# A change to a kernel

A Trainium2 kernel in Tile. Each change is traced through the code before it is run; then its result is given, and at the end why.

## The inputs

The reference program's inputs, by name, type and shape:

~~~text
L0_attn_x: float32 [1, 8192, 512]
L0_attn_W_in: float32 [2048, 512]
L0_attn_W_conv: float32 [1024, 1, 4]
L0_attn_W_xproj: float32 [64, 1024]
L0_attn_W_dt: float32 [1024, 32]
L0_attn_b_dt: float32 [1024]
L0_attn_A_log: float32 [1024, 16]
L0_attn_D: float32 [1024]
L0_attn_W_out: float32 [512, 1024]
L0_ffn_w_gate: float32 [1408, 512]
L0_ffn_w_up: float32 [1408, 512]
L0_ffn_w_down: float32 [512, 1408]
L0_c: float32 [1, 512]
L0_wmod: float32 [512, 3072]
~~~

## The kernel

This version passes the check below. Parts that the changes do not touch are left out, as marked.

~~~python
from contextlib import ExitStack
import concourse.bass as bass
import concourse.tile as tile
from concourse import mybir
from concourse.masks import make_identity
from concourse._compat import with_exitstack
F32 = mybir.dt.float32
U32 = mybir.dt.uint32
AF = mybir.ActivationFunctionType
ALU = mybir.AluOpType
AX = mybir.AxisListType
PSUM = bass.MemoryType.PSUM
DRAM = bass.MemoryType.DRAM
P = 128
EPS = 1e-5
BLK = 16
def _layernorm(nc, small, src, dst, mhalf):
    st = small.tile([P, 6], F32, tag="st", name="st")
    nc.vector.bn_stats(st, src)
    mv = small.tile([P, 2], F32, tag="mv", name="mv")
    nc.vector.bn_aggr(mv, st)
    ve = small.tile([P, 1], F32, tag="ve", name="ve")
    nc.vector.tensor_scalar(ve, mv[:, 1:2], EPS, None, ALU.add)
    rstd = small.tile([P, 1], F32, tag="rstd", name="rstd")
    nc.gpsimd.tensor_tensor(rstd, ve, mhalf, ALU.pow)
    nc.vector.tensor_scalar(dst, src, mv[:, 0:1], rstd, ALU.subtract, ALU.mult)
def _clamp_gate(nc, pool, out, src, mul):
    sgn = pool.tile([P, src.shape[-1]], F32, tag="sgn", name="sgn")
    nc.vector.tensor_scalar(sgn, src, 0.0, 2.0 * mul, ALU.is_ge, ALU.mult)
    mag = pool.tile([P, src.shape[-1]], F32, tag="mag", name="mag")
    nc.scalar.activation(mag, src, AF.Abs)
    nc.vector.tensor_scalar(mag, mag, 0.25, None, ALU.max)
    nc.vector.scalar_tensor_tensor(out, sgn, mul, mag, ALU.subtract, ALU.mult)
def _fp4_steps(nc, work, small, src, dst, n, slope0, first):
    nb = n // BLK
    blocks = lambda t: t.rearrange("p (b k) -> p b k", k=BLK)
    spread = lambda t: t.unsqueeze(2).to_broadcast([P, nb, BLK])
    magic = float(2**21 + 1)
    t = {}
    def scales():
        am = small.tile([P, nb], F32, tag="am", name="am")
        nc.vector.tensor_reduce(am, blocks(src), AX.X, ALU.max, apply_absolute_value=True)
        sc = t["sc"] = small.tile([P, nb], F32, tag="sc", name="sc")
        nc.vector.tensor_scalar(sc, am, 1.0 / 6.0, 1e-12, ALU.mult, ALU.max)
        rs = small.tile([P, nb], F32, tag="rs", name="rs")
        nc.vector.reciprocal(rs, sc)
        xn = t["xn"] = work.tile([P, n], F32, tag="xn", name="xn")
        first.tensor_tensor(blocks(xn), blocks(src), spread(rs), ALU.mult)
    def leads():
        a = t["a"] = work.tile([P, n], F32, tag="a", name="a")
        nc.scalar.activation(a, t["xn"], AF.Abs)
        e = t["e"] = work.tile([P, n], F32, tag="e", name="e")
        nc.scalar.activation(e, a, AF.Identity, bias=slope0, scale=2.2)
    def rounds():
        a, e, xn = t.pop("a"), t.pop("e"), t["xn"]
        nc.vector.scalar_tensor_tensor(e, a, 2.0, e, ALU.add, ALU.max)
        nc.vector.tensor_scalar(e.bitcast(U32), e.bitcast(U32), 0xFFE00000, None, ALU.bitwise_and)
        nc.vector.scalar_tensor_tensor(xn, e, magic, xn, ALU.mult, ALU.add)
        nc.vector.scalar_tensor_tensor(xn, e, -magic, xn, ALU.mult, ALU.add)
    def values():
        xn = t.pop("xn")
        to = xn if dst is None else dst
        nc.gpsimd.tensor_tensor(blocks(to), blocks(xn), spread(t.pop("sc")), ALU.mult)
        return to
    return scales, leads, rounds, values
def _fp4(*args):
    for step in _fp4_steps(*args):
        step()
# ... lines 69 to 87 left out
):
    nc = tc.nc
    L, DM = x.shape
    DI = w_outT.shape[0]
    FF = w_gate.shape[0]
    NS = a_log.shape[2]
    RK = w_dtT.shape[0]
    NK = DM // P
    ND = DI // P
    NF = FF // P
    T = 512
    NJ = T // P
    NC = L // T
    NH = 4
    DH = ND // NH
    GN = 2
    NG = NS // GN
    glob = ctx.enter_context(tc.tile_pool(name="glob", bufs=1))
    dram = ctx.enter_context(tc.tile_pool(name="dram", bufs=1, space=DRAM))
    small = ctx.enter_context(tc.tile_pool(name="small", bufs=4))
    ident = glob.tile([P, P], F32, tag="ident", name="ident")
    make_identity(nc, ident)
    mhalf = glob.tile([P, 1], F32, tag="mhalf", name="mhalf")
    nc.gpsimd.memset(mhalf, -0.5)
    slope0 = glob.tile([P, 1], F32, tag="slope0", name="slope0")
    nc.gpsimd.memset(slope0, -1.72)
    sc = glob.tile([P, NK], F32, tag="silu_c", name="silu_c")
    x1 = [dram.tile([T, DM], F32, tag=f"x1_{k}", name=f"x1_{k}") for k in range(NC)]
    wqs = {
        key: dram.tile([P, a, b], F32, tag=f"wq_{key}", name=f"wq_{key}")
        for key, a, b in (("g", NK, FF), ("u", NK, FF), ("d", NF, DM))
    }
    rows = dram.tile([2, DM], F32, tag="rows", name="rows")
    with ExitStack() as ma:
        wp = ma.enter_context(tc.tile_pool(name="wa", bufs=1))
        xp = ma.enter_context(tc.tile_pool(name="xp", bufs=3))
        xcp = ma.enter_context(tc.tile_pool(name="xcp", bufs=2 * ND + 4))
        zp = ma.enter_context(tc.tile_pool(name="zp", bufs=2))
        w_o = wp.tile([P, ND, DM], F32, tag="w_o", name="w_o")
        cw = wp.tile([P, ND, 4], F32, tag="cw", name="cw")
        bdt = wp.tile([P, ND], F32, tag="bdt", name="bdt")
        dsk = wp.tile([P, ND], F32, tag="dsk", name="dsk")
        na = wp.tile([P, ND, NS], F32, tag="na", name="na")
        state = wp.tile([P, ND, NS], F32, tag="state", name="state")
        tail = wp.tile([P, ND, 3], F32, tag="tail", name="tail")
        sa = wp.tile([P, NK], F32, tag="sa", name="sa")
        ca1 = wp.tile([P, NK], F32, tag="ca1", name="ca1")
        wi = ma.enter_context(tc.tile_pool(name="wi", bufs=1))
        w_in = wi.tile([P, NK, 2 * DI], F32, tag="w_in", name="w_in")
        w_xp = wi.tile([P, ND, RK + 2 * NS], F32, tag="w_xp", name="w_xp")
        w_dt = wi.tile([RK, DI], F32, tag="w_dt", name="w_dt")
        s1 = ma.enter_context(tc.tile_pool(name="s1", bufs=1))
        s2 = ma.enter_context(tc.tile_pool(name="s2", bufs=2))
        scr = ma.enter_context(tc.tile_pool(name="scr", bufs=2, space=DRAM))
        SLOT_S = NG * DH
        SLOT_C = NH * SLOT_S
        NSLOT = NC * SLOT_C
        hT, xcs, bcd, dbcs, deltas, dus, zs, ys, bct, xts, pend = ({} for _ in range(11))
        events = {}
        BEGIN, GAP, END = range(3)
        def at(slot, moment, fn, *args):
            events.setdefault((slot, moment), []).append((fn, args))
        def run(slot, moment):
            for fn, args in events.pop((slot, moment), ()):
                fn(*args)
        pools = {}
        def mm_tile(name):
            return pools["mm"].tile([P, T], F32, tag="mm", name=name)
        def cv_tile(name):
            return pools["cv"].tile([P, T], F32, tag="cv", name=name)
        def load_x(k, j, key):
            xt = xp.tile([P, DM], F32, tag="x", name=f"x{key}_{k}_{j}")
            nc.sync.dma_start(xt, x[k * T + j * P : k * T + (j + 1) * P, :])
            xts[key, k, j] = xt
        def norm(k, j):
            xt = xts["n", k, j]
            st = small.tile([P, 6], F32, tag="st", name="st")
            nc.vector.bn_stats(st, xt)
            mv = small.tile([P, 2], F32, tag="mv", name="mv")
            nc.vector.bn_aggr(mv, st)
            ve = small.tile([P, 1], F32, tag="ve", name="ve")
            nc.vector.tensor_scalar(ve, mv[:, 1:2], EPS, None, ALU.add)
            rstd = small.tile([P, 1], F32, tag="rstd", name="rstd")
            nc.gpsimd.tensor_tensor(rstd, ve, mhalf, ALU.pow)
            pend["mv", k, j] = mv, rstd
        def norm_x(k, j):
            xt = xts.pop(("n", k, j))
            mv, rstd = pend.pop(("mv", k, j))
            off = small.tile([P, 1], F32, tag="off", name="off")
            nc.vector.tensor_scalar(off, mv[:, 0:1], rstd, -1.0, ALU.mult, ALU.mult)
            xh = s1.tile([P, DM], F32, tag="xh", name=f"xh_{k}_{j}")
            nc.scalar.activation(xh, xt, AF.Identity, bias=off, scale=rstd)
            pend["xh", k, j] = xh
        def norm_t(k, j):
            if j == 0:
                hT[k] = s2.tile([P, NK, T], F32, tag="hT", name=f"hT_{k}")
            xh = pend.pop(("xh", k, j))
            pt = cv_tile(f"pt_{k}_{j}")
            for f in range(NK):
                nc.tensor.transpose(pt[:, f * P : (f + 1) * P], xh[:, f * P : (f + 1) * P], ident)
            pend["pt", k, j] = pt
        def norm_out(k, j):
            pt = pend.pop(("pt", k, j))
            for f in range(NK):
                nc.scalar.activation(
                    hT[k][:, f, j * P : (j + 1) * P], pt[:, f * P : (f + 1) * P],
                    AF.Identity, bias=sa[:, f : f + 1], scale=ca1[:, f : f + 1],
                )
        def in_proj(k, o, ps):
            for f in range(NK):
                nc.tensor.matmul(
                    ps, lhsT=w_in[:, f, o : o + P], rhs=hT[k][:, f, :],
                    start=(f == 0), stop=(f == NK - 1),
                )
        def conv_mm(k, d):
            v = cv_tile(f"cv_{k}_{d}")
            in_proj(k, d * P, v)
            pend["v", k, d] = v
        def conv_diag(k, d):
            taps = s1.tile([P, 4, P], F32, tag="taps", name=f"taps_{k}_{d}")
            for i in range(4):
                nc.scalar.activation(taps[:, i, :], ident, AF.Copy, scale=cw[:, d, i : i + 1])
            pend["taps", k, d] = taps
        def conv_raw(k, d):
            v = pend["v", k, d]
            raw = s2.tile([P, T + 3], F32, tag="raw", name=f"raw_{k}_{d}")
            nc.gpsimd.tensor_copy(raw[:, 0:3], tail[:, d, :])
            nc.scalar.activation(raw[:, 3 : T + 3], v, AF.Copy)
            nc.gpsimd.tensor_copy(tail[:, d, :], raw[:, T : T + 3])
            pend["raw", k, d] = raw
        def conv_taps(k, d):
            v, raw, taps = pend["v", k, d], pend["raw", k, d], pend.pop(("taps", k, d))
            for i in range(4):
                nc.tensor.matmul(
                    v, lhsT=taps[:, i, :], rhs=raw[:, i : i + T], start=(i == 0), stop=(i == 3)
                )
        def conv_act(k, d):
            nc.scalar.activation(pend["raw", k, d][:, 0:T], pend["v", k, d], AF.Tanh)
        def conv_out(k, d):
            v, raw = pend.pop(("v", k, d)), pend.pop(("raw", k, d))
            xc = xcp.tile([P, T], F32, tag="xc", name=f"xc_{k}_{d}")
            nc.vector.scalar_tensor_tensor(xc, raw[:, 0:T], 1.0, v, ALU.add, ALU.mult)
            xcs[k, d] = xc
        def x_proj(k, half):
            if half == 0:
                pend["pb", k] = mm_tile(f"pb_{k}")
            pb = pend["pb", k]
            for d in range(half * (ND // 2), (half + 1) * (ND // 2)):
                nc.tensor.matmul(
                    pb[: RK + 2 * NS, :], lhsT=w_xp[:, d, :], rhs=xcs[k, d],
                    start=(d == 0), stop=(d == ND - 1),
                )
        def x_proj_out(k):
            pb = pend.pop(("pb", k))
            dbc = s1.tile([RK + 2 * NS, T], F32, tag="dbc", name=f"dbc_{k}")
            nc.scalar.activation(dbc, pb[: RK + 2 * NS, :], AF.Copy)
            bc = scr.tile([2 * NS, T], F32, tag="bc", name=f"bc_{k}")
            nc.sync.dma_start(bc, dbc[RK:, :])
            dbcs[k], bcd[k] = dbc, bc
        def prep_mm(k, h):
            for i in range(DH):
                d = h * DH + i
                pd = mm_tile(f"pd_{k}_{d}") if i % 2 else cv_tile(f"pd_{k}_{d}")
                nc.tensor.matmul(
                    pd, lhsT=w_dt[:, d * P : (d + 1) * P], rhs=dbcs[k][:RK, :], start=True, stop=True
                )
                pend["pd", k, d] = pd
        def prep(k, h):
            delta = s2.tile([P, DH, T], F32, tag="delta", name=f"delta_{k}_{h}")
            for i in range(DH):
                d = h * DH + i
                nc.scalar.activation(
                    delta[:, i, :], pend.pop(("pd", k, d)), AF.Softplus, bias=bdt[:, d : d + 1]
                )
            deltas[k, h] = delta
        def make_du(k, h, i):
            du = pools["du"].tile([P, T], F32, tag="du", name=f"du_{k}_{h}_{i}")
            nc.gpsimd.tensor_tensor(du, deltas[k, h][:, i, :], xcs[k, h * DH + i], ALU.mult)
            dus[k, h, i] = du
        def z_mm(k, h, j):
            pz = mm_tile(f"pz_{k}_{h}_{j}").rearrange("p (b n) -> p b n", b=2)
            o = DI + h * DH * P
            for b in range(2):
                t0 = (j + b) * P
                for f in range(NK):
                    nc.tensor.matmul(
                        pz[:, b, :], lhsT=hT[k][:, f, t0 : t0 + P], rhs=w_in[:, f, o : o + DH * P],
                        start=(b == 0 and f == 0), stop=(f == NK - 1), skip_group_check=True,
                    )
            pend["z", k, h, j] = pz
        def z_act(k, h, j):
            if j == 0:
                zs[k, h] = zp.tile([P, NJ, DH * P], F32, tag="z", name=f"z_{k}_{h}")
            nc.scalar.activation(zs[k, h][:, j : j + 2, :], pend["z", k, h, j], AF.Tanh, scale=0.5)
        def z_out(k, h, j):
            z = zs[k, h][:, j : j + 2, :]
            nc.vector.scalar_tensor_tensor(z, z, 1.0, pend.pop(("z", k, h, j)), ALU.add, ALU.mult)
        def skip_act(k, d):
            dx = s1.tile([P, T], F32, tag="dx", name=f"dx_{k}_{d}")
            nc.scalar.activation(dx, xcs[k, d], AF.Copy, scale=dsk[:, d : d + 1])
            pend["dx", k, d] = dx
        def add_y(k, h, i, src, start, stop):
            y = ys[k, h]
            for j in range(NJ):
                nc.tensor.matmul(
                    y[:, j, i * P : (i + 1) * P], lhsT=src[:, j * P : (j + 1) * P], rhs=ident,
                    start=start and j % 2 == 0, stop=stop, is_transpose=True, skip_group_check=True,
                )
        def skip(k, d):
            h, i = divmod(d, DH)
            add_y(k, h, i, pend.pop(("dx", k, d)), False, False)
        def gate(k, h, j):
            z = zs[k, h][:, j : j + 2, :]
            nc.vector.tensor_tensor(z, z, ys[k, h][:, j : j + 2, :], ALU.mult)
        def gate_t(k, h, i):
            pg = mm_tile(f"pgt_{k}_{h}_{i}")
            for j in range(NJ):
                nc.tensor.transpose(
                    pg[:, j * P : (j + 1) * P], zs[k, h][:, j, i * P : (i + 1) * P], ident
                )
            pend["pg", k, h, i] = pg
        def gate_out(k, h, i):
            nc.scalar.activation(xcs[k, h * DH + i], pend.pop(("pg", k, h, i)), AF.Copy)
        def out_mm(k, j, half):
            if half == 0:
                pend["po", k, j] = mm_tile(f"po_{k}_{j}")
            for d in range(half * (ND // 2), (half + 1) * (ND // 2)):
                nc.tensor.matmul(
                    pend["po", k, j], lhsT=xcs[k, d][:, j * P : (j + 1) * P], rhs=w_o[:, d, :],
                    start=(d == 0), stop=(d == ND - 1),
                )
        def out_add(k, j):
            xt = xts.pop(("r", k, j))
            nc.vector.tensor_tensor(xt, xt, pend.pop(("po", k, j)), ALU.add)
            nc.sync.dma_start(x1[k][j * P : (j + 1) * P, :], xt)
        def where(slot):
            k, r = divmod(slot, SLOT_C)
            h, r = divmod(r, SLOT_S)
            g, i = divmod(r, DH)
            return k, h, g, i
        def load_bc(n):
            k, h, g, _ = where(n * DH)
            for b, pool in enumerate((pools["b"], pools["c"])):
                t = pool.tile([P, GN, T], F32, tag="bc", name=f"bc{b}_{n}")
                src = bcd[k][b * NS + g * GN : b * NS + (g + 1) * GN, :]
                nc.sync.dma_start(t, src.partition_broadcast(P))
                bct[n, b] = t
        def make_db(slot):
            k, h, g, i = where(slot)
            db = pools["db"].tile([P, GN, T], F32, tag="db", name=f"db_{slot}")
            nc.gpsimd.tensor_tensor(
                db, bct[slot // DH, 0], dus[k, h, i].unsqueeze(1).to_broadcast([P, GN, T]), ALU.mult
            )
            pend["db", slot] = db
        def make_da(slot, q):
            k, h, g, i = where(slot)
            d, n = h * DH + i, g * GN + q
            da = pools["da"].tile([P, T], F32, tag="da", name=f"da_{slot}_{q}")
            nc.scalar.activation(da, deltas[k, h][:, i, :], AF.Exp, scale=na[:, d, n : n + 1])
            pend["da", slot, q] = da
        def add_up(slot, hc):
            k, h, g, i = where(slot)
            if g == 0 and i == 0:
                ys[k, h] = pools["y"].tile([P, NJ, DH * P], F32, tag="y", name=f"y_{k}_{h}")
            for q in range(GN):
                add_y(k, h, i, hc[:, q, :], g == 0 and i == 0 and q == 0, g == NG - 1 and q == GN - 1)
        def unit(slot):
# ... lines 355 to 358 left out
            to = pools["h"].tile([P, GN, T], F32, tag="hp", name=f"hp_{slot}") if far else hs
# ... lines 360 to 370 left out
            for q in range(1, GN):
                if slot + 1 < NSLOT:
                    make_da(slot + 1, q)
            run(slot, GAP)
            if slot + 2 < NSLOT:
                make_db(slot + 2)
            c_rows = bct[slot // DH, 1]
            if far:
                nc.gpsimd.tensor_tensor(to, to, c_rows, ALU.mult)
                at(slot + 2, BEGIN, add_up, slot, to)
            else:
                nc.vector.tensor_copy(carry, hs[:, :, T - 1])
                hc = pools["h"].tile([P, GN, T], F32, tag="hc", name=f"hc_{slot}")
                nc.vector.tensor_tensor(hc, hs, c_rows, ALU.mult)
                if g == 0 and i == 0:
                    at(slot + 1, BEGIN, add_up, slot, hc)
                else:
                    add_up(slot, hc)
            if i == DH - 1:
                del bct[slot // DH, 0], bct[slot // DH, 1]
            run(slot, END)
        for k in range(NC):
            b, e, n = (k - 1) * SLOT_C, k * SLOT_C, (k + 1) * SLOT_C
            for m, o in enumerate((-3, -1, 15, 21, 37, 43, 45, 47)):
                h, j = divmod(m, 2)
                at(e + o, BEGIN, z_mm, k, h, 2 * j)
                at(e + o + 1, GAP, z_act, k, h, 2 * j)
                at(e + o + 1, END, z_out, k, h, 2 * j)
            for j, o in enumerate((-10, -8, -4, -2)) if k else ():
                at(b + o - 7, BEGIN, load_x, k, j, "n")
                at(b + o - 3, GAP, norm, k, j)
                at(b + o - 2, GAP, norm_x, k, j)
                at(b + o, BEGIN, norm_t, k, j)
                at(b + o + 1, GAP, norm_out, k, j)
            for d in range(ND) if k else ():
                o = b + 6 * d + d // 2 * 2
                at(o, BEGIN, conv_mm, k, d)
                at(o + 1, GAP, conv_raw, k, d)
                at(o + 1, GAP, conv_diag, k, d)
                at(o + 3, BEGIN, conv_taps, k, d)
                at(o + 4, GAP, conv_act, k, d)
                at(o + 5, GAP, conv_out, k, d)
            if k:
                at(b + 54, BEGIN, x_proj, k, 0)
                at(b + 55, BEGIN, x_proj, k, 1)
                at(b + 56, GAP, x_proj_out, k)
            for h, o in enumerate((-6, 12, 26, 40)):
                at(e + o, BEGIN, prep_mm, k, h)
                at(e + o + 1, GAP, prep, k, h)
                r = e + h * SLOT_S
                for i in range(DH):
                    at(e + o + 2 + i, GAP, make_du, k, h, i)
                    at(r + 2 + 4 * i, GAP, skip_act, k, h * DH + i)
                    at(r + 4 + 4 * i, BEGIN, skip, k, h * DH + i)
                r += SLOT_S
                for j in range(0, NJ, 2):
                    at(r, END if j else GAP, gate, k, h, j)
                for i in range(DH):
                    at(r + 1 + 2 * i, BEGIN, gate_t, k, h, i)
                    at(r + 2 + 2 * i, GAP, gate_out, k, h, i)
            for j, o in enumerate((5, 8, 23, 29)):
                at(n + (o - 3 if k < NC - 1 or j == NJ - 1 else j - 4), BEGIN, load_x, k, j, "r")
                at(n + o, BEGIN, out_mm, k, j, 0)
                at(n + o + 1, BEGIN, out_mm, k, j, 1)
                at(n + o + 2, END, out_add, k, j)
        order = ma.enter_context(ExitStack())
        order.enter_context(tc.manual_schedule())
        with tc.tile_pool(name="modp", bufs=1, side="right") as mp, tc.tile_pool(
            name="rawp", bufs=4, side="right"
        ) as rp, tc.tile_pool(name="qp", bufs=2, side="right") as qp, tc.tile_pool(
            name="xnp", bufs=3, side="right"
        ) as xnp, tc.tile_pool(name="qsm", bufs=3, side="right") as qsm, tc.tile_pool(
            name="p1", bufs=1, space=PSUM
        ) as p1, tc.tile_pool(name="p2", bufs=2, space=PSUM) as p2, tc.tile_pool(
            name="p3", bufs=3, space=PSUM
        ) as p3:
            pools.update(mm=p2, cv=p3)
            halves = {}
            def on(h, fn, *args):
                halves.setdefault(h, []).append((fn, args))
            class Work:
                @staticmethod
                def tile(shape, dtype, tag, name):
                    full = (xnp if tag == "xn" else qp).tile([P, 2 * DM], dtype, tag=tag, name=name)
                    return full[:, : shape[1]]
            cc = mp.tile([P, NK], F32, tag="cc", name="cc")
            nc.sync.dma_start(cc, c)
            items = []
            for key, src in (("g", w_gate), ("u", w_up)):
                for r in range(0, NF, 2):
                    items.append((key, src, r, min(2, NF - r)))
            for r in range(NK):
                for o in range(0, NF, 8):
                    items.append(("d", r, o, min(8, NF - o)))
            state_of = {}
            def fetch(m):
                if m >= len(items):
                    return
                key, *what = items[m]
                raw = rp.tile([P, 2 * DM], F32, tag="raw", name=f"wraw_{m}")
                if key == "d":
                    r, o, nb = what
                    raw = raw[:, : nb * P]
                    nc.sync.dma_start(raw, w_down[r * P : (r + 1) * P, o * P : (o + nb) * P])
                else:
                    src, r, nr = what
                    raw = raw[:, : nr * DM]
                    nc.sync.dma_start(
                        raw.rearrange("p (b n) -> p b n", b=nr),
                        src[r * P : (r + nr) * P, :].rearrange("(b p) n -> p b n", p=P),
                    )
                state_of[m] = _fp4_steps(
                    nc, Work, qsm, raw, None, raw.shape[1], slope0, nc.gpsimd
                )
            def step(m, n):
                state_of[m, n] = state_of[m][n]()
            def turn(m):
                q = state_of.pop((m, 3))
                state_of[m, "pt"] = pts = []
                for b0 in range(0, q.shape[1] // P, 4):
                    nb = min(4, q.shape[1] // P - b0)
                    pt = p2.tile([P, 4, P], F32, tag="pt", name=f"pt_{m}_{b0}")
                    for b in range(nb):
                        nc.tensor.transpose(pt[:, b, :], q[:, (b0 + b) * P : (b0 + b + 1) * P], ident)
                    pts.append((b0, nb, pt))
            def keep(m):
                key, *what = items[m]
                for b0, nb, pt in state_of.pop((m, "pt")):
                    wt = qp.tile([P, NK, P], F32, tag="wt", name=f"wt_{m}_{b0}")
                    if key == "d":
                        r, o, _ = what
                        nc.vector.tensor_tensor(
                            wt[:, :nb, :], pt[:, :nb, :],
                            gates["b"][:, r * P : (r + 1) * P].unsqueeze(1).to_broadcast([P, nb, P]),
                            ALU.mult,
                        )
                        nc.sync.dma_start(
                            wqs["d"][:, o + b0 : o + b0 + nb, r * P : (r + 1) * P], wt[:, :nb, :]
                        )
                    else:
                        r = what[1] + b0 // NK
                        nc.scalar.activation(wt, pt, AF.Copy)
                        nc.sync.dma_start(wqs[key][:, :, r * P : (r + 1) * P], wt)
            gates = {}
            def mod_fetch(idx):
                state_of["mod", idx] = wms = []
                for b in range(2):
                    wm = rp.tile([P, 2, DM], F32, tag="raw", name=f"wm_{idx}_{b}")
                    nc.sync.dma_start(
                        wm,
                        wmod[b * 2 * P : (b + 1) * 2 * P, idx * DM : (idx + 1) * DM].rearrange(
                            "(k p) n -> p k n", p=P
                        ),
                    )
                    wms.append(wm)
            def mod_mm(idx):
                wms = state_of.pop(("mod", idx))
                gates[idx] = ps = mm_tile(f"mod_{idx}")
                for k in range(NK):
                    nc.tensor.matmul(
                        ps, lhsT=scb[:, k, :], rhs=wms[k // 2][:, k % 2, :],
                        start=(k == 0), stop=(k == NK - 1),
                    )
            def mod_row(idx):
                row = mp.tile([1, DM], F32, tag="row", name=f"row{idx}")
                nc.vector.tensor_scalar(row, gates.pop(idx)[0:1, :], float(idx - 3), None, ALU.add)
                nc.sync.dma_start(rows[idx - 3 : idx - 2, :], row)
            def mod_gate(idx, key, mul):
                gates[key] = mp.tile([P, DM], F32, tag="gate", name=f"gate_{key}")
                _clamp_gate(nc, mp, gates[key], gates.pop(idx), mul)
            def gate_wo(d):
                nc.gpsimd.tensor_tensor(w_o[:, d, :], w_o[:, d, :], gates["a"], ALU.mult)
            wm = [w_o[:, idx * NK : (idx + 1) * NK, :] for idx in range(2)]
            def shift_scale(idx):
                pc = p1.tile([P, NK], F32, tag="pc", name=f"pc_{idx}")
                for f in range(NK):
                    for k in range(NK):
                        nc.tensor.matmul(
                            pc[:, f : f + 1], lhsT=wm[idx][:, k, f * P : (f + 1) * P],
                            rhs=sc[:, k : k + 1], start=(k == 0), stop=(k == NK - 1),
                        )
                if idx == 0:
                    nc.vector.tensor_copy(sa, pc)
                else:
                    nc.vector.tensor_scalar(ca1, pc, 1.0, None, ALU.add)
            def load_wm(idx):
                nc.sync.dma_start(
                    wm[idx], wmod[:, idx * DM : (idx + 1) * DM].rearrange("(k p) n -> p k n", p=P)
                )
            def load_wo():
                nc.sync.dma_start(w_o, w_outT.rearrange("(k p) n -> p k n", p=P))
            def load_rest():
                nc.sync.dma_start(w_xp, w_xpT.rearrange("(k p) n -> p k n", p=P))
                nc.sync.dma_start(w_dt, w_dtT)
                nc.sync.dma_start(bdt, b_dt)
                nc.sync.dma_start(dsk, d_skip)
            def load_z():
                nc.sync.dma_start(
                    w_in[:, :, DI:], w_inT[:, DI:].rearrange("(k p) n -> p k n", p=P)
                )
            def neg_a():
                nc.vector.tensor_scalar(cw, cw, 0.5, None, ALU.mult)
                nc.scalar.activation(na, na, AF.Exp)
                nc.vector.tensor_scalar(na, na, -1.0, None, ALU.mult)
            load_x(0, 0, "n")
            load_wm(0)
            load_wm(1)
            load_x(0, 1, "n")
            load_x(0, 2, "n")
            fetch(0)
            nc.sync.dma_start(w_in[:, :, :DI], w_inT[:, :DI].rearrange("(k p) n -> p k n", p=P))
            nc.sync.dma_start(cw, w_conv)
            fetch(1)
            nc.sync.dma_start(na, a_log)
            fetch(2)
            th = mp.tile([P, NK], F32, tag="th", name="th")
            nc.scalar.activation(th, cc, AF.Tanh, scale=0.5)
            nc.vector.tensor_scalar(cc, cc, 0.5, None, ALU.mult)
            nc.vector.scalar_tensor_tensor(sc, th, 1.0, cc, ALU.add, ALU.mult)
            nc.gpsimd.memset(state, 0.0)
            nc.gpsimd.memset(tail, 0.0)
# ... lines 592 to 594 left out
            scb = mp.tile([P, NK, P], F32, tag="scb", name="scb")
            nc.vector.tensor_copy(scb, sc.unsqueeze(2).to_broadcast([P, NK, P]))
            NI = len(items)
            for m in range(NI):
                on(2 * m, fetch, m + 3)
# ... lines 600 to 605 left out
            for j in range(1, NJ):
                on(j - 1, norm, 0, j)
                on(j - 1, norm_x, 0, j)
                on(j - 1, norm_t, 0, j) if j < NJ - 1 else on(6, norm_t, 0, j)
            on(0, load_x, 0, NJ - 1, "n")
            on(0, shift_scale, 0)
            on(1, shift_scale, 1)
            for j in range(NJ):
                on(5 if j < NJ - 1 else 6, norm_out, 0, j)
            on(4, neg_a)
            on(8, load_rest)
            on(7, load_wo)
            on(14, load_z)
            for d in range(ND):
                h = 7 + 3 * d
# ... lines 621 to 626 left out
            on(7 + 3 * ND - 3, x_proj, 0, 0)
            on(7 + 3 * ND + 2, x_proj, 0, 1)
            on(7 + 3 * ND + 2, x_proj_out, 0)
            for h, idx in ((12, 2), (18, 5), (24, 3), (28, 4)):
                on(h - 3, mod_fetch, idx)
                on(h, mod_mm, idx)
                if idx in (3, 4):
                    on(h + 1, mod_row, idx)
            on(13, mod_gate, 2, "a", 0.5)
            for d in range(ND):
                on(15 + d, gate_wo, d)
            on(24, mod_gate, 5, "b", 1.0)
            for h in range(max(halves) + 1):
                for fn, args in halves.pop(h, ()):
                    fn(*args)
        own = dict(reuse_waits="tile")
        with ExitStack() as sa_:
            for name, bufs in (("du", 2 * DH), ("b", 3), ("c", 3), ("db", 3), ("h", 2)):
                pools[name] = sa_.enter_context(
                    tc.tile_pool(name=f"{name}p", bufs=bufs, side="right", **own)
                )
            for name, bufs in (("mm", 1), ("y", 1), ("cv", 1)):
                pools[name] = ma.enter_context(
                    tc.tile_pool(name=f"p{name}", bufs=bufs, space=PSUM, **own)
                )
            pools["da"] = sa_.enter_context(tc.tile_pool(name="pda", bufs=GN, space=PSUM, **own))
            ph = sa_.enter_context(tc.tile_pool(name="ph", bufs=1, space=PSUM, **own))
            hs = ph.tile([P, GN, T], F32, tag="hs", name="hs")
            first, last = min(events)[0], max(events)[0]
            for slot in range(first, NSLOT):
                run(slot, BEGIN)
                if slot == -2:
                    load_bc(0)
# ... lines 660 to 665 left out
                if slot >= 0:
                    if slot % DH == 0 and slot // DH + 2 < NSLOT // DH:
                        load_bc(slot // DH + 2)
                    unit(slot)
                else:
                    run(slot, GAP)
                    run(slot, END)
        order.close()
        wq = ctx.enter_context(tc.tile_pool(name="wq", bufs=1, side="right", **own))
        wg = wq.tile([P, NK, FF], F32, tag="wg", name="wg")
        wu = wq.tile([P, NK, FF], F32, tag="wu", name="wu")
        sb = wq.tile([P, DM], F32, tag="sb", name="sb")
        cb1 = wq.tile([P, DM], F32, tag="cb1", name="cb1")
        NCH = [(o, min(512, FF - o)) for o in range(0, FF, 512)]
        nc.sync.dma_start(sb, rows[0:1, :].partition_broadcast(P))
        nc.sync.dma_start(cb1, rows[1:2, :].partition_broadcast(P))
        for o, w in NCH:
            for t, key in ((wg, "g"), (wu, "u")):
                nc.sync.dma_start(t[:, :, o : o + w], wqs[key][:, :, o : o + w])
        for slot in range(NSLOT, last + 1):
            for moment in (BEGIN, GAP, END):
                run(slot, moment)
    with ExitStack() as fa:
        wq2 = fa.enter_context(tc.tile_pool(name="wq2", bufs=1, **own))
        wd = wq2.tile([P, NF, DM], F32, tag="wd", name="wd")
        nc.sync.dma_start(wd, wqs["d"])
        wide = fa.enter_context(tc.tile_pool(name="wide", bufs=2, **own))
        work = fa.enter_context(tc.tile_pool(name="fwork", bufs=2, **own))
        fsm = fa.enter_context(tc.tile_pool(name="fsm", bufs=3, **own))
        io = fa.enter_context(tc.tile_pool(name="fio", bufs=3, **own))
        pdn = fa.enter_context(tc.tile_pool(name="pdn", bufs=2, space=PSUM, **own))
        pgu = fa.enter_context(tc.tile_pool(name="pgu", bufs=2, space=PSUM, **own))
        ptp = fa.enter_context(tc.tile_pool(name="ptp", bufs=2, space=PSUM, **own))
        def transposed(src, nblk, put):
            for b0 in range(0, nblk, 4):
                nb = min(4, nblk - b0)
                pt = ptp.tile([P, 4, P], F32, tag="mm", name="pt")
                for b in range(nb):
                    nc.tensor.transpose(pt[:, b, :], src[:, (b0 + b) * P : (b0 + b + 1) * P], ident)
                put(b0, nb, pt)
        NT = L // P
        def head(t):
            xt = io.tile([P, DM], F32, tag="x1", name=f"x1_{t}")
            nc.sync.dma_start(xt, x1[t // NJ][t % NJ * P : (t % NJ + 1) * P, :])
            h2 = work.tile([P, DM], F32, tag="h2", name=f"h2_{t}")
            _layernorm(nc, small, xt, h2, mhalf)
            nc.gpsimd.tensor_tensor(h2, h2, cb1, ALU.mult)
            nc.gpsimd.tensor_tensor(h2, h2, sb, ALU.add)
            q = work.tile([P, DM], F32, tag="xq", name=f"xq_{t}")
            _fp4(nc, work, fsm, h2, q, DM, slope0, nc.vector)
            return xt, q
        def up(t, q):
            qT = work.tile([P, NK, P], F32, tag="xqT", name=f"xqT_{t}")
            transposed(q, NK, lambda b0, nb, pt: nc.scalar.activation(
                qT[:, b0 : b0 + nb, :], pt[:, :nb, :], AF.Copy))
            hb = wide.tile([P, FF], F32, tag="h", name=f"h_{t}")
            for o, w in NCH:
                pg = pgu.tile([P, 512], F32, tag="pg", name=f"pg_{t}_{o}")
                pu = pgu.tile([P, 512], F32, tag="pu", name=f"pu_{t}_{o}")
                for ps, wt in ((pg, wg), (pu, wu)):
                    for k in range(NK):
                        nc.tensor.matmul(
                            ps[:, :w], lhsT=qT[:, k, :], rhs=wt[:, k, o : o + w],
                            start=(k == 0), stop=(k == NK - 1),
                        )
                g = wide.tile([P, 512], F32, tag="g", name=f"g_{t}_{o}")
                nc.scalar.activation(g[:, :w], pg[:, :w], AF.Silu)
                nc.vector.tensor_tensor(hb[:, o : o + w], g[:, :w], pu[:, :w], ALU.mult)
            hq = wide.tile([P, FF], F32, tag="q", name=f"hq_{t}")
            _fp4(nc, work, fsm, hb, hq, FF, slope0, nc.vector)
            return hq
        def down(t, xt, hq):
            hT = wide.tile([P, NF, P], F32, tag="hqT", name=f"hqT_{t}")
            transposed(hq, NF, lambda b0, nb, pt: nc.scalar.activation(
                hT[:, b0 : b0 + nb, :], pt[:, :nb, :], AF.Copy))
            po = pdn.tile([P, DM], F32, tag="po", name=f"po2_{t}")
            for f in range(NF):
                nc.tensor.matmul(
                    po, lhsT=hT[:, f, :], rhs=wd[:, f, :], start=(f == 0), stop=(f == NF - 1)
                )
            nc.vector.tensor_tensor(xt, xt, po, ALU.add)
            nc.sync.dma_start(out[t * P : (t + 1) * P, :], xt)
        nxt, pend = head(0), None
        for t in range(NT):
            xt, q = nxt
# ... lines 751 to 753 left out
            if pend is not None:
# ... lines 755 to 757 left out
def kernel(**inputs):
# ... lines 759 to 762 left out
    from concourse.bass_utils import run_bass_kernel_spmd as _run
    a = {k[3:]: _np.asarray(v) for k, v in inputs.items()}
    x = a["attn_x"]
    cols = lambda v: v.reshape((-1, 128) + v.shape[1:]).swapaxes(0, 1)
    laid = {
        "x": x[0],
# ... lines 769 to 777 left out
        "w_up": a["ffn_w_up"],
        "w_down": a["ffn_w_down"],
        "c": cols(a["c"][0]),
        "wmod": a["wmod"],
# ... lines 782 to 784 left out
    for name, v in laid.items():
        v = _np.ascontiguousarray(v)
        arrays[f"in_{name}_dram"] = v
        args.append(nc.dram_tensor(f"in_{name}_dram", v.shape, _mybir.dt.from_np(v.dtype), kind="ExternalInput").ap())
    args.append(nc.dram_tensor("out_0_dram", laid["x"].shape, _mybir.dt.from_np(_np.dtype("float32")), kind="ExternalOutput").ap())
# ... lines 790 to 794 left out
~~~

## The check

Each version is built for the chip and then run in the instruction-level simulator with its race detector on. The run must end, and the outputs must be finite and agree with the reference within bounds. A version can fail by a data race, a semaphore race, a deadlock, NaN or inf, wrong values, a read of memory that it has not written, or a refusal by the build. The simulator fills memory that was never written with NaN and refuses most reads of bytes that still belong to an earlier tile. Tile gives a tile its slot at its first write; tiles of one tag take their slots in the order in which the code first writes them, while other ready work may be reordered; a deadlock over slots is found when the kernel is built.

## Change 1, to the kernel above

~~~diff
--- before.py
+++ after.py
@@ -115,9 +115,9 @@
     x1 = [dram.tile([T, DM], F32, tag=f"x1_{k}", name=f"x1_{k}") for k in range(NC)]
     wqs = {
         key: dram.tile([P, a, b], F32, tag=f"wq_{key}", name=f"wq_{key}")
-        for key, a, b in (("g", NK, FF), ("u", NK, FF), ("d", NF, DM))
+        for key, a, b in (("g", NK, FF), ("u", NK, FF))
     }
-    rows = dram.tile([2, DM], F32, tag="rows", name="rows")
+    rows = dram.tile([3, DM], F32, tag="rows", name="rows")
     with ExitStack() as ma:
         wp = ma.enter_context(tc.tile_pool(name="wa", bufs=1))
         xp = ma.enter_context(tc.tile_pool(name="xp", bufs=3))
@@ -151,6 +151,9 @@
             for fn, args in events.pop((slot, moment), ()):
                 fn(*args)
         pools = {}
+        def run_all(slot):
+            for moment in (BEGIN, GAP, END):
+                run(slot, moment)
         def mm_tile(name):
             return pools["mm"].tile([P, T], F32, tag="mm", name=name)
         def cv_tile(name):
@@ -396,7 +399,7 @@
                 at(e + o, BEGIN, z_mm, k, h, 2 * j)
                 at(e + o + 1, GAP, z_act, k, h, 2 * j)
                 at(e + o + 1, END, z_out, k, h, 2 * j)
-            for j, o in enumerate((-10, -8, -4, -2)) if k else ():
+            for j, o in enumerate((-14, -12, -10, -8) if k == 1 else (-10, -8, -4, -2)) if k else ():
                 at(b + o - 7, BEGIN, load_x, k, j, "n")
                 at(b + o - 3, GAP, norm, k, j)
                 at(b + o - 2, GAP, norm_x, k, j)
@@ -436,7 +439,7 @@
         order = ma.enter_context(ExitStack())
         order.enter_context(tc.manual_schedule())
         with tc.tile_pool(name="modp", bufs=1, side="right") as mp, tc.tile_pool(
-            name="rawp", bufs=4, side="right"
+            name="rawp", bufs=3, side="right"
         ) as rp, tc.tile_pool(name="qp", bufs=2, side="right") as qp, tc.tile_pool(
             name="xnp", bufs=3, side="right"
         ) as xnp, tc.tile_pool(name="qsm", bufs=3, side="right") as qsm, tc.tile_pool(
@@ -459,26 +462,16 @@
             for key, src in (("g", w_gate), ("u", w_up)):
                 for r in range(0, NF, 2):
                     items.append((key, src, r, min(2, NF - r)))
-            for r in range(NK):
-                for o in range(0, NF, 8):
-                    items.append(("d", r, o, min(8, NF - o)))
             state_of = {}
             def fetch(m):
                 if m >= len(items):
                     return
-                key, *what = items[m]
-                raw = rp.tile([P, 2 * DM], F32, tag="raw", name=f"wraw_{m}")
-                if key == "d":
-                    r, o, nb = what
-                    raw = raw[:, : nb * P]
-                    nc.sync.dma_start(raw, w_down[r * P : (r + 1) * P, o * P : (o + nb) * P])
-                else:
-                    src, r, nr = what
-                    raw = raw[:, : nr * DM]
-                    nc.sync.dma_start(
-                        raw.rearrange("p (b n) -> p b n", b=nr),
-                        src[r * P : (r + nr) * P, :].rearrange("(b p) n -> p b n", p=P),
-                    )
+                _, src, r, nr = items[m]
+                raw = rp.tile([P, 2 * DM], F32, tag="raw", name=f"wraw_{m}")[:, : nr * DM]
+                nc.sync.dma_start(
+                    raw.rearrange("p (b n) -> p b n", b=nr),
+                    src[r * P : (r + nr) * P, :].rearrange("(b p) n -> p b n", p=P),
+                )
                 state_of[m] = _fp4_steps(
                     nc, Work, qsm, raw, None, raw.shape[1], slope0, nc.gpsimd
                 )
@@ -487,72 +480,61 @@
             def turn(m):
                 q = state_of.pop((m, 3))
                 state_of[m, "pt"] = pts = []
-                for b0 in range(0, q.shape[1] // P, 4):
-                    nb = min(4, q.shape[1] // P - b0)
-                    pt = p2.tile([P, 4, P], F32, tag="pt", name=f"pt_{m}_{b0}")
-                    for b in range(nb):
-                        nc.tensor.transpose(pt[:, b, :], q[:, (b0 + b) * P : (b0 + b + 1) * P], ident)
-                    pts.append((b0, nb, pt))
+                for b in range(items[m][3]):
+                    pt = p2.tile([P, NK, P], F32, tag="pt", name=f"pt_{m}_{b}")
+                    for f in range(NK):
+                        o = b * DM + f * P
+                        nc.tensor.transpose(pt[:, f, :], q[:, o : o + P], ident)
+                    pts.append(pt)
             def keep(m):
-                key, *what = items[m]
-                for b0, nb, pt in state_of.pop((m, "pt")):
-                    wt = qp.tile([P, NK, P], F32, tag="wt", name=f"wt_{m}_{b0}")
-                    if key == "d":
-                        r, o, _ = what
-                        nc.vector.tensor_tensor(
-                            wt[:, :nb, :], pt[:, :nb, :],
-                            gates["b"][:, r * P : (r + 1) * P].unsqueeze(1).to_broadcast([P, nb, P]),
-                            ALU.mult,
-                        )
-                        nc.sync.dma_start(
-                            wqs["d"][:, o + b0 : o + b0 + nb, r * P : (r + 1) * P], wt[:, :nb, :]
-                        )
-                    else:
-                        r = what[1] + b0 // NK
-                        nc.scalar.activation(wt, pt, AF.Copy)
-                        nc.sync.dma_start(wqs[key][:, :, r * P : (r + 1) * P], wt)
+                key, _, r, _ = items[m]
+                for b, pt in enumerate(state_of.pop((m, "pt"))):
+                    wt = qp.tile([P, NK, P], F32, tag="wt", name=f"wt_{m}_{b}")
+                    nc.scalar.activation(wt, pt, AF.Copy)
+                    nc.sync.dma_start(wqs[key][:, :, (r + b) * P : (r + b + 1) * P], wt)
             gates = {}
-            def mod_fetch(idx):
-                state_of["mod", idx] = wms = []
-                for b in range(2):
-                    wm = rp.tile([P, 2, DM], F32, tag="raw", name=f"wm_{idx}_{b}")
-                    nc.sync.dma_start(
-                        wm,
-                        wmod[b * 2 * P : (b + 1) * 2 * P, idx * DM : (idx + 1) * DM].rearrange(
-                            "(k p) n -> p k n", p=P
-                        ),
-                    )
-                    wms.append(wm)
-            def mod_mm(idx):
-                wms = state_of.pop(("mod", idx))
-                gates[idx] = ps = mm_tile(f"mod_{idx}")
-                for k in range(NK):
+            def mod_fetch(idx, b):
+                wm = mp.tile([P, 2, DM], F32, tag="wm", name=f"wm_{idx}_{b}")
+                nc.sync.dma_start(
+                    wm,
+                    wmod[b * 2 * P : (b + 1) * 2 * P, idx * DM : (idx + 1) * DM].rearrange(
+                        "(k p) n -> p k n", p=P
+                    ),
+                )
+                state_of["mod"] = wm
+            def mod_mm(idx, b):
+                wm = state_of.pop("mod")
+                if b == 0:
+                    gates[idx] = mm_tile(f"mod_{idx}")
+                for k in range(2):
                     nc.tensor.matmul(
-                        ps, lhsT=scb[:, k, :], rhs=wms[k // 2][:, k % 2, :],
-                        start=(k == 0), stop=(k == NK - 1),
+                        gates[idx], lhsT=scb[:, 2 * b + k, :], rhs=wm[:, k, :],
+                        start=(b == 0 and k == 0), stop=(b == 1 and k == 1),
                     )
             def mod_row(idx):
-                row = mp.tile([1, DM], F32, tag="row", name=f"row{idx}")
+                row = mp.tile([P, DM], F32, tag="row", name=f"row{idx}")[0:1, :]
                 nc.vector.tensor_scalar(row, gates.pop(idx)[0:1, :], float(idx - 3), None, ALU.add)
                 nc.sync.dma_start(rows[idx - 3 : idx - 2, :], row)
+            def gate_row():
+                nc.sync.dma_start(rows[2:3, :], gates["b"][0:1, :])
             def mod_gate(idx, key, mul):
-                gates[key] = mp.tile([P, DM], F32, tag="gate", name=f"gate_{key}")
+                gates[key] = mp.tile([P, DM], F32, tag={"a": "gate", "b": "row"}[key], name=f"gate_{key}")
                 _clamp_gate(nc, mp, gates[key], gates.pop(idx), mul)
             def gate_wo(d):
                 nc.gpsimd.tensor_tensor(w_o[:, d, :], w_o[:, d, :], gates["a"], ALU.mult)
             wm = [w_o[:, idx * NK : (idx + 1) * NK, :] for idx in range(2)]
+            pc2 = p1.tile([P, 2, NK], F32, tag="pc", name="pc")
             def shift_scale(idx):
-                pc = p1.tile([P, NK], F32, tag="pc", name=f"pc_{idx}")
+                pc = pc2[:, idx, :]
                 for f in range(NK):
                     for k in range(NK):
                         nc.tensor.matmul(
                             pc[:, f : f + 1], lhsT=wm[idx][:, k, f * P : (f + 1) * P],
                             rhs=sc[:, k : k + 1], start=(k == 0), stop=(k == NK - 1),
                         )
-                if idx == 0:
-                    nc.vector.tensor_copy(sa, pc)
-                else:
-                    nc.vector.tensor_scalar(ca1, pc, 1.0, None, ALU.add)
+            def shift_scale_out():
+                nc.vector.tensor_copy(sa, pc2[:, 0, :])
+                nc.vector.tensor_scalar(ca1, pc2[:, 1, :], 1.0, None, ALU.add)
             def load_wm(idx):
                 nc.sync.dma_start(
                     wm[idx], wmod[:, idx * DM : (idx + 1) * DM].rearrange("(k p) n -> p k n", p=P)
@@ -582,7 +564,6 @@
             nc.sync.dma_start(cw, w_conv)
             fetch(1)
             nc.sync.dma_start(na, a_log)
-            fetch(2)
             th = mp.tile([P, NK], F32, tag="th", name="th")
             nc.scalar.activation(th, cc, AF.Tanh, scale=0.5)
             nc.vector.tensor_scalar(cc, cc, 0.5, None, ALU.mult)
@@ -596,7 +577,7 @@
             nc.vector.tensor_copy(scb, sc.unsqueeze(2).to_broadcast([P, NK, P]))
             NI = len(items)
             for m in range(NI):
-                on(2 * m, fetch, m + 3)
+                on(2 * m, fetch, m + 2)
                 on(2 * m, step, m, 0)
                 on(2 * m + 1, step, m, 1)
                 on(2 * m + 3, step, m, 2)
@@ -610,32 +591,38 @@
             on(0, load_x, 0, NJ - 1, "n")
             on(0, shift_scale, 0)
             on(1, shift_scale, 1)
+            on(4, neg_a)
+            on(4, shift_scale_out)
             for j in range(NJ):
                 on(5 if j < NJ - 1 else 6, norm_out, 0, j)
-            on(4, neg_a)
+            on(7, load_wo)
             on(8, load_rest)
-            on(7, load_wo)
-            on(14, load_z)
+            on(11, load_z)
             for d in range(ND):
-                h = 7 + 3 * d
+                h = 7 + 5 * d // 2
                 on(h, conv_mm, 0, d)
                 on(h + 1, conv_raw, 0, d)
                 on(h + 1, conv_diag, 0, d)
                 on(h + 2, conv_taps, 0, d)
                 on(h + 3, conv_act, 0, d)
                 on(h + 4, conv_out, 0, d)
-            on(7 + 3 * ND - 3, x_proj, 0, 0)
-            on(7 + 3 * ND + 2, x_proj, 0, 1)
-            on(7 + 3 * ND + 2, x_proj_out, 0)
-            for h, idx in ((12, 2), (18, 5), (24, 3), (28, 4)):
-                on(h - 3, mod_fetch, idx)
-                on(h, mod_mm, idx)
+            on(20, x_proj, 0, 0)
+            on(29, x_proj, 0, 1)
+            on(29, x_proj_out, 0)
+            for n, idx in enumerate((2, 5, 3, 4)):
+                h = 8 + 6 * n
+                for b in range(2):
+                    on(h - 5 + 3 * b, mod_fetch, idx, b)
+                    on(h - 3 + 3 * b, mod_mm, idx, b)
                 if idx in (3, 4):
                     on(h + 1, mod_row, idx)
-            on(13, mod_gate, 2, "a", 0.5)
+            on(9, mod_gate, 2, "a", 0.5)
             for d in range(ND):
-                on(15 + d, gate_wo, d)
-            on(24, mod_gate, 5, "b", 1.0)
+                on(12 + d, gate_wo, d)
+            on(15, mod_gate, 5, "b", 1.0)
+            on(16, gate_row)
+            for slot in range(-21, -4):
+                on(max(12, 33 + slot) if slot < -6 else 30, run_all, slot)
             for h in range(max(halves) + 1):
                 for fn, args in halves.pop(h, ()):
                     fn(*args)
@@ -652,10 +639,10 @@
             pools["da"] = sa_.enter_context(tc.tile_pool(name="pda", bufs=GN, space=PSUM, **own))
             ph = sa_.enter_context(tc.tile_pool(name="ph", bufs=1, space=PSUM, **own))
             hs = ph.tile([P, GN, T], F32, tag="hs", name="hs")
-            first, last = min(events)[0], max(events)[0]
-            for slot in range(first, NSLOT):
+            last = max(events)[0]
+            for slot in range(-4, NSLOT):
                 run(slot, BEGIN)
-                if slot == -2:
+                if slot == -4:
                     load_bc(0)
                     load_bc(1)
                 if slot == -1:
@@ -683,12 +670,12 @@
             for t, key in ((wg, "g"), (wu, "u")):
                 nc.sync.dma_start(t[:, :, o : o + w], wqs[key][:, :, o : o + w])
         for slot in range(NSLOT, last + 1):
-            for moment in (BEGIN, GAP, END):
-                run(slot, moment)
+            run_all(slot)
     with ExitStack() as fa:
         wq2 = fa.enter_context(tc.tile_pool(name="wq2", bufs=1, **own))
         wd = wq2.tile([P, NF, DM], F32, tag="wd", name="wd")
-        nc.sync.dma_start(wd, wqs["d"])
+        gb = wq2.tile([P, DM], F32, tag="gb", name="gb")
+        nc.sync.dma_start(gb, rows[2:3, :].partition_broadcast(P))
         wide = fa.enter_context(tc.tile_pool(name="wide", bufs=2, **own))
         work = fa.enter_context(tc.tile_pool(name="fwork", bufs=2, **own))
         fsm = fa.enter_context(tc.tile_pool(name="fsm", bufs=3, **own))
@@ -703,6 +690,15 @@
                 for b in range(nb):
                     nc.tensor.transpose(pt[:, b, :], src[:, (b0 + b) * P : (b0 + b + 1) * P], ident)
                 put(b0, nb, pt)
+        def quantize_down():
+            for r in range(NK):
+                raw = wide.tile([P, FF], F32, tag="h", name="wraw")
+                nc.sync.dma_start(raw, w_down[r * P : (r + 1) * P, :])
+                q = wide.tile([P, FF], F32, tag="q", name="wq_q")
+                _fp4(nc, work, fsm, raw, q, FF, slope0, nc.vector)
+                transposed(q, NF, lambda b0, nb, pt: nc.vector.tensor_tensor(
+                    wd[:, b0 : b0 + nb, r * P : (r + 1) * P], pt[:, :nb, :],
+                    gb[:, r * P : (r + 1) * P].unsqueeze(1).to_broadcast([P, nb, P]), ALU.mult))
         NT = L // P
         def head(t):
             xt = io.tile([P, DM], F32, tag="x1", name=f"x1_{t}")
@@ -751,6 +747,8 @@
             if t + 1 < NT:
                 nxt = head(t + 1)
             hq = up(t, q)
+            if t == 0:
+                quantize_down()
             if pend is not None:
                 down(*pend)
             pend = (t, xt, hq)
~~~

### Trace

1. The hunks, in order.
- `wqs` loses key "d"; `rows` grows to `[3, DM]`.
- `run_all` is added.
- Chunk 1's norm offsets become (-14,-12,-10,-8).
- `rawp` goes from 4 buffers to 3.
- The "d" items and their `fetch`/`turn`/`keep` branches go; prefetch distance becomes 2.
- `mod_fetch`/`mod_mm` are split by `b`, using a new tag "wm". `mod_row` and gate "b" share tag "row". `gate_row` is new.
- `pc2` holds both shift and scale; `shift_scale_out` is new.
- The halves are retimed, and slots -21..-5 now run inside them.
- The main loop starts at -4, with `load_bc` at -4.
- `gb` and `quantize_down` are added in the last phase.
Parts of `unit` and the lines around the `step`, `turn` and `keep` schedule are left out. The offsets fit ND=8, NK=4, DH=2, NG=8, SLOT_S=16, SLOT_C=64; these are used below.

2. Does every event before slot -4 still run? For k=1, b=0. `load_x` is at -21,-19,-17,-15; `norm` at -17,-15,-13,-11; `norm_x` at -16,-14,-12,-10; `norm_t` at -14,-12,-10,-8; `norm_out` at -13,-11,-9,-7. For k=0, `prep_mm` is at -6 and `prep` at -5. `z_mm` starts at -3 and `make_du` at -4. `range(-21, -4)` covers all the early ones, and `range(-4, NSLOT)` takes the rest. `make_du` needs `pools["du"]`, which exists by -4. Nothing is orphaned.

3. Is `prep_mm(0,0)` fed? Slots -6 and -5 run at half 30. `x_proj_out` runs at 29, after `x_proj(0,1)` in the same half. `conv_out` is at 11,13,16,18,21,23,26,28, so chunks 0..3 exist at half 20 and 4..7 at 29. `w_xp` and `w_dt` are loaded at 8, before both uses. `load_bc(0)` at slot -4 reads `bcd[0]`, stored at 29.

4. Could tag "cv" (3 banks) run out under manual order? `conv_mm` is at 7,9,12,14,17,19,22,24, each held to +4. Chunk 1's `pt` tiles live in halves 19-20, 21-22, 23-24, 25-26.
- Half 19: v4, v5, pt0, three tiles.
- Half 21: `conv_out(4)` is queued before `run_all`, then v5, pt1.
- Half 22: `conv_mm(6)` comes before `norm_out`: v5, v6, pt1, three.
- Half 24: v6, v7, pt2, three. Half 25: v6, v7, pt3, three.
- Half 30: `pd_0_0` alone.
At no point is a fourth needed before a release already queued ahead.

5. Tag "mm" (2 banks): mod2 spans 5-9, mod5 11-15, mod3 17-21, pb 20-29, mod4 23-27, pd_0_1 30. The peak is two. Banks in total: pc 1, mm 2, pt 2, cv 3 = 8, as before. The interleaved open groups sit in different banks, so one `start` cannot clear another's bits.

6. SBUF rings in the halves. `taps` (1 buffer) is written at h+1 and read at h+2: 8-9, 10-11, 13-14, 15-16, 18-19, 20-21, 23-24, 25-26, disjoint. `raw` in s2 (2): at 13, `conv_out(1)` is registered before `conv_raw(2)`; at 18, `conv_out(3)` before `conv_raw(4)`; never three. `xh` (1): `norm_t(1,0)` runs at BEGIN of -14 and `norm_x(1,1)` at GAP. `x` (3): the fourth load, at -15, follows `norm_x(1,0)` at -16.

7. `rawp` with 3: `fetch(m+2)` precedes `step(m,0)` at half 2m, so raws m, m+1, m+2 are live, exactly three. Later steps read `xn`, `a`, `e`, `sc` and `slope0`, not `raw`. The next fetch, at 2m+2, comes after raw m's release.

8. The split modulation. Fetches are at 3,6 / 9,12 / 15,18 / 21,24 and products at 5,8 / 11,14 / 17,20 / 23,26. The single key `"mod"` is always popped before it is set again, and the one "wm" slot alternates the same way. `scb[:, 2 * b + k, :]` gives columns 0..3; `start` is only on the first and `stop` on the last. `mod_gate(2)` at 9 follows product 8, and `mod_gate(5)` at 15 follows 14. `gate_wo` at 12..19 follows gate "a" and `load_wo` at 7.

9. Tag "row" has one slot: gate "b" at 15, its last reader `gate_row` at 16, row3 at 21, row4 at 27. Each earlier tile's last DMA is queued first. All are `[P, DM]`. `scb` repeats `sc` over its columns, so every partition of gate "b" is the same row and `gates["b"][0:1, :]` loses nothing.

10. `pc2`: does `shift_scale(1)` spoil `pc2[:, 0, :]`? Its `start` clears bits over the bank, and the Trainium skill's PSUM page says data stays. Every column group of index 0 was complete by then, none resumes. `shift_scale_out` at 4 writes `sa` and `ca1` before `norm_out` at 5. The VectorE instructions take one PSUM input each. `load_wo` at 7 still follows the reads of `wm`.

11. Space: the modulation pool gains "wm" (4096 bytes); `rawp` loses one 4096-byte slot. `row` was already reserved at full width. Later, `gb` adds 2048 bytes after the large `ma` pools have closed; growth is small.

12. `quantize_down`: who writes `wd` before `down`? It runs at t=0 after `up(0)`, and `down(0)` comes at t=1. For r=0..3, `transposed(q, NF, ...)` fills `wd[:, b0 : b0 + nb, r * P : (r + 1) * P]`; all NF blocks by four column groups are covered. Rows of `w_down` are quantized along FF in blocks of 16, as before, then multiplied by the same gate slice. `pt` is the only PSUM input, `gb` is in SBUF, and the output is SBUF. The lambda's `r` is used at once.

13. Deadlock over tag "q" (2 buffers)? `hq_0` keeps one slot until `down(0)`, which needs `wd`. The order is hq_0, wq_q x4, hq_1. The four `wq_q` tiles can reuse the other slot in turn, since slots come from a free pool and each is freed by its transposes. A strict rotation would instead put the second `wq_q` on `hq_0`'s slot and lock; this is the point with most at stake. Tag "h": `hb_0` is consumed within `up(0)`, so nothing is pinned. In tags "xn", "a", "e" nothing outlives its `_fp4` call. `q_1` sits in "xq", untouched. Tag "mm" of `ptp` is drained by each put, which needs only `gb`.

14. `gb` reads `rows[2:3, :]`, written by `gate_row` at half 16; it is a tracked DRAM tile, just as `sb` and `cb1` read rows 0 and 1. No reader of `wqs["d"]` remains.

15. Weighing: no fault was found. The riskiest new access is the reuse of tag "q" while `hq_0` is held, closed by `bufs=2` on `wide` with free-pool slots; next comes the full three-bank "cv" occupancy in halves 19-25, closed by the order of `conv_out` and `run_all`. The forecast is that the version passes, with a slot deadlock as the residual risk.

Verdict before the run: it passes the check (chance of passing: 84 in 100).

### Result

The version passed the check.

## Why change 1 passed

A near version deadlocked:

~~~text
DeadlockException: Deadlock detected!
Tile mod_3_887 (needed by I-888, InstMatmult from kernel.py::511) is waiting for a slot of tag 'mm' of pool 'p2' (bufs=2); all of that tag's slots are held by mod_5_727, pb_0_810.
If the tiles on a line above must be live at the same time, raise bufs= for their tag or give some of them another tag.
  line 788, in kernel: with _tile.TileContext(nc) as tc:
~~~

From that version to this one (the hunks that bear on the fault; 5 others are left out):

~~~diff
--- before.py
+++ after.py
@@ -612,14 +610,16 @@
             on(29, x_proj, 0, 1)
             on(29, x_proj_out, 0)
-            for h, idx in ((14, 2), (18, 5), (22, 3), (25, 4)):
-                on(h - 4, mod_fetch, idx)
-                on(h, mod_mm, idx)
+            for n, idx in enumerate((2, 5, 3, 4)):
+                h = 8 + 6 * n
+                for b in range(2):
+                    on(h - 5 + 3 * b, mod_fetch, idx, b)
+                    on(h - 3 + 3 * b, mod_mm, idx, b)
                 if idx in (3, 4):
                     on(h + 1, mod_row, idx)
-            on(15, mod_gate, 2, "a", 0.5)
+            on(9, mod_gate, 2, "a", 0.5)
             for d in range(ND):
-                on(16 + d, gate_wo, d)
-            on(25, mod_gate, 5, "b", 1.0)
-            on(26, gate_row)
+                on(12 + d, gate_wo, d)
+            on(15, mod_gate, 5, "b", 1.0)
+            on(16, gate_row)
             for slot in range(-21, -4):
                 on(max(12, 33 + slot) if slot < -6 else 30, run_all, slot)
~~~

The two-slot `mm` tag of pool `p2` is where the near version broke. The halves run under `tc.manual_schedule()`, so a tile written before a slot's release in code order waits for ever if that release stands behind work that needs the blocked engine.

In the near version `on(h, mod_mm, idx)` first writes `mod_5` at half 18, but `on(25, mod_gate, 5, "b", 1.0)` reads it only at 25. `pb_0` is first written by `x_proj` at 20 and freed by `x_proj_out` at 29. `mod_3` is due at 22, between them. The message names exactly this: `mod_3_887` waits while `mod_5_727` and `pb_0_810` hold both slots.

Now `h = 8 + 6 * n` puts the two products of `mod_5` at 11 and 14, and `on(15, mod_gate, 5, "b", 1.0)` frees it five halves before `pb_0`. `mod_3` spans 17 to 21 and `mod_4` 23 to 27, so `pb_0` never has more than one companion. `pd_0_1` comes at 30, after `pb_0` is gone.

The deciding rule is that a tag has `bufs` slots and a tile takes one at its first write, from the check's text and the message. The near version stopped while being built, so no program reached a chip; the pass settles nothing about the chip.

The trace in hindsight. Step 5 decides it: it lists mod5 at 11-15, mod3 at 17-21, pb at 20-29 and mod4 at 23-27, "The peak is two", which recounts correctly. Step 15 ranks tag "q" and "cv" ahead of it, though the near failure lay in "mm". Its "full three-bank "cv" occupancy in halves 19-25" is false: halves 21 and 23 hold at most two tiles (v5 with pt1, v6 with pt2). The result settles the open doubt of step 13: holding `hq_0` while four `wq_q` tiles pass through the two-slot tag does not deadlock. Step 12's order around `down` is printed in the last hunk of the change; step 1's fitted sizes, such as NG=8 and SLOT_S=16, are inferred, not printed.

To carry over. When manually ordered steps are retimed, list for each PSUM tag the half of every first write and last read, long-lived accumulators such as `pb` included, and check that the live tiles never exceed `bufs` when a new one is first written.
